# First full version of the fused layernorm, causal attention, projection and SiLU-gate kernel, hand-synchronised on five engines

A Trainium2 kernel in raw Bass, reviewed for correctness before it was run.

## The reference

~~~python
import numpy as np
import jax
import jax.numpy as jnp
def _softmax(x, axis=-1):
    return jax.nn.softmax(x, axis=axis)
def _gelu(x):
    return jax.nn.gelu(x, approximate=True)
def _silu(x):
    return jax.nn.silu(x)
def _sigmoid(x):
    return jax.nn.sigmoid(x)
def _layernorm(x, axis=-1, eps=1e-05):
    m = jnp.mean(x, axis=axis, keepdims=True)
    v = jnp.var(x, axis=axis, keepdims=True)
    return (x - m) / jnp.sqrt(v + eps)
def _scatter_add(tgt, idx, src, axis=0):
    return tgt.at[idx].add(src)
def _segment_sum(src, seg, n):
    return jax.ops.segment_sum(src, seg, n)
kernel_name = 'mk_recurrent_d1_jaxref_r8_bbd420'
def setup_inputs(seed: int=0):
    np.random.seed(seed)
    _w = jnp.asarray
    def _L0_attn_setup():
        import jax, jax.numpy as jnp
        import numpy as np
        B, S, E, H, Dh = (2, 256, 128, 16, 64)
        key = jax.random.key(seed)
        ks = jax.random.split(key, 8)
        w = 0.02
        return {'x': jax.random.normal(ks[0], (B, S, E), jnp.float32), 'Wq': jax.random.normal(ks[1], (H, Dh, E), jnp.float32) * w, 'bq': jax.random.normal(ks[2], (H, Dh), jnp.float32) * w, 'Wk': jax.random.normal(ks[3], (H, Dh, E), jnp.float32) * w, 'bk': jax.random.normal(ks[4], (H, Dh), jnp.float32) * w, 'Wv': jax.random.normal(ks[5], (H, Dh, E), jnp.float32) * w, 'bv': jax.random.normal(ks[6], (H, Dh), jnp.float32) * w, 'proj': jax.random.normal(ks[7], (H * Dh, E), jnp.float32) * w}
    _L0_attn_in = _L0_attn_setup()
    def _L0_ffn_setup():
        import jax, jax.numpy as jnp
        import numpy as np
        INT4_QMAX = 7.0
        def simulate_quantize_int4(w):
            scale = jnp.max(jnp.abs(w)) / INT4_QMAX
            q = jnp.clip(jnp.round(w / scale), -8.0, 7.0)
            return q * scale
        key = jax.random.key(seed)
        k_x, k_w, k_bias, k_a, k_b = jax.random.split(key, 5)
        d_in, features, rank = (128, 128, 16)
        x = jax.random.normal(k_x, (4, 1024, d_in), dtype=jnp.float32)
        kernel = jax.random.normal(k_w, (d_in, features), dtype=jnp.float32)
        bias = jax.random.normal(k_bias, (features,), dtype=jnp.float32)
        a = jax.random.normal(k_a, (d_in, rank), dtype=jnp.float32) * (1.0 / np.sqrt(d_in))
        b = jax.random.normal(k_b, (rank, features), dtype=jnp.float32) * 0.01
        return {'x': x, 'kernel': kernel, 'bias': bias, 'a': a, 'b': b}
    _L0_ffn_in = _L0_ffn_setup()
    _d = {'L0_attn_x': _L0_attn_in['x'], 'L0_attn_Wq': _L0_attn_in['Wq'], 'L0_attn_bq': _L0_attn_in['bq'], 'L0_attn_Wk': _L0_attn_in['Wk'], 'L0_attn_bk': _L0_attn_in['bk'], 'L0_attn_Wv': _L0_attn_in['Wv'], 'L0_attn_bv': _L0_attn_in['bv'], 'L0_attn_proj': _L0_attn_in['proj'], 'L0_ffn_kernel': _L0_ffn_in['kernel'], 'L0_ffn_bias': _L0_ffn_in['bias'], 'L0_ffn_a': _L0_ffn_in['a'], 'L0_ffn_b': _L0_ffn_in['b']}
    _x0 = _d['L0_attn_x']
    _d['L0_attn_x'] = jax.random.normal(jax.random.fold_in(jax.random.key(seed), 1), (4, 1024, 128), dtype=_x0.dtype)
    del _x0
    return _d
def reference(L0_attn_x, L0_attn_Wq, L0_attn_bq, L0_attn_Wk, L0_attn_bk, L0_attn_Wv, L0_attn_bv, L0_attn_proj, L0_ffn_kernel, L0_ffn_bias, L0_ffn_a, L0_ffn_b):
    def _L0_attn_ref(x, Wq, bq, Wk, bk, Wv, bv, proj):
        import jax, jax.numpy as jnp
        import numpy as np
        B, S, E, H, Dh = (2, 256, 128, 16, 64)
        b, s, e = x.shape
        h, dh, _ = Wq.shape
        scale = jnp.sqrt(jnp.asarray(dh, x.dtype))
        q = jnp.einsum('bse,hde->bhsd', x, Wq) + bq[None, :, None, :]
        k = jnp.einsum('bse,hde->bhsd', x, Wk) + bk[None, :, None, :]
        v = jnp.einsum('bse,hde->bhsd', x, Wv) + bv[None, :, None, :]
        causal = jnp.triu(jnp.ones((s, s), bool), 1)
        scores = jnp.einsum('bhsd,bhtd->bhst', q, k) / scale
        scores = jnp.where(causal[None, None], -jnp.inf, scores)
        att = jax.nn.softmax(scores, axis=-1) / scale
        z = jnp.einsum('bhst,bhtd->bhsd', att, v)
        z = z.reshape(b, s, h * dh)
        return z @ proj
    def _L0_ffn_ref(x, kernel, bias, a, b):
        import jax, jax.numpy as jnp
        import numpy as np
        INT4_QMAX = 7.0
        def simulate_quantize_int4(w):
            scale = jnp.max(jnp.abs(w)) / INT4_QMAX
            q = jnp.clip(jnp.round(w / scale), -8.0, 7.0)
            return q * scale
        w = simulate_quantize_int4(kernel)
        y = jnp.einsum('bsd,df->bsf', x, w) + bias
        lora = jnp.einsum('bsr,rf->bsf', jnp.einsum('bsd,dr->bsr', x, a), b)
        return y + lora
    x = L0_attn_x
    xn = _layernorm(x, axis=-1)
    s = _L0_attn_ref(xn, L0_attn_Wq, L0_attn_bq, L0_attn_Wk, L0_attn_bk, L0_attn_Wv, L0_attn_bv, L0_attn_proj)
    g = _silu(_L0_ffn_ref(xn, L0_ffn_kernel, L0_ffn_bias, L0_ffn_a, L0_ffn_b))
    x = x + s * g
    return x
_drawn_inputs = setup_inputs
def setup_inputs(seed=0):
    import zlib
    import numpy as np
    out = dict(_drawn_inputs(seed))
    spreads = {}
    factors = {'L0_attn_Wq': 8.0,
     'L0_attn_bq': 8.0,
     'L0_attn_Wk': 8.0,
     'L0_attn_bk': 8.0,
     'L0_attn_Wv': 4.568,
     'L0_attn_bv': 4.16,
     'L0_attn_proj': 3.116,
     'L0_ffn_kernel': 3.774,
     'L0_ffn_bias': 8.0,
     'L0_ffn_a': 8.0,
     'L0_ffn_b': 8.0}
    for name, (base, spread) in spreads.items():
        noise = np.random.default_rng([zlib.crc32(name.encode()), seed]).standard_normal(out[name].shape)
        drawn = base * np.exp(spread * noise) if base else spread * noise
        out[name] = jnp.asarray(drawn.astype(out[name].dtype))
    for name, factor in factors.items():
        out[name] = (out[name] * factor).astype(out[name].dtype)
    return out
~~~

## The kernel

A first version; none has passed the check yet.

The kernel computes x + attention(layernorm(x)) * silu(quantised FFN + LoRA) with every intermediate kept on chip. It walks 32 units (8 head pairs by 4 batches) as one software pipeline whose item order is shared by all engines, and a device loop covers units 1 to 28. Precision comes from splitting float32r operands into hi and lo parts. The row maximum is folded into the score matmul through an extra ones/-max row, and the softmax denominator comes from an extra V column. Cumulative semaphores with computed targets order all buffers, and output tiles are double-buffered.

~~~python
import concourse.bass as bass
from concourse import mybir
from contextlib import ExitStack
F32 = mybir.dt.float32
F32R = mybir.dt.float32r
ALU = mybir.AluOpType
ACT = mybir.ActivationFunctionType
AX = mybir.AxisListType
P = 128
B, S, E = 4, 1024, 128
H, D = 16, 64
HP = H // 2
T = S // P
HALF = 4 * P
R = 16
EPS = 1e-5
SCALE = float(D) ** 0.5
QMAX, QMIN = 7.0, -8.0
ROUND = 1.5 * 2.0 ** 23
LOW = -3.0e38
PIECES = [[(0, 0, 4)], [(1, 1, 3), (3, 3, 1)], [(2, 2, 2)],
          [(0, 4, 4)], [(1, 4, 4)], [(2, 4, 4)], [(3, 4, 4)], [(4, 4, 4)], [(5, 5, 3), (7, 7, 1)], [(6, 6, 2)]]
NPC = len(PIECES)
FIRST_OF, LAST_OF = {0: 0, 1: 3}, {0: 2, 1: 9}
MASKED = [k for k in range(NPC) if any(j == s for j, s, _ in PIECES[k])]
MAXES = [(i, 0, P * (i + 1), True) for i in range(4)]
for _i in range(4, T):
    MAXES += [(_i, 0, HALF, False), (_i, HALF, P * (_i - 3), True)]
NMX = len(MAXES)
LAG = 2
SLOTS = 4
UNITS = B * HP
BODY = range(1, 1 + B)
LOOPS = (UNITS - 1) // B
REST = range(1 + B * LOOPS, UNITS)
def unit_items(u):
    items = []
    for k in range(2 * NPC):
        items.append(("score", u, k))
        if k >= LAG:
            items.append(("pv", u, k - LAG))
        elif u:
            items.append(("pv", u - 1, 2 * NPC + k - LAG))
        if k == 1:
            items.append(("maxT", u, 1))
        if k == 3 and u:
            items.append(("zT", u - 1, 1))
        if k == 6 and u:
            items.append(("proj", u - 1, 0))
        if k == 16:
            items.append(("zT", u, 0))
        if u % B == 0 and k == 9:
            items.append(("gate", u, 0))
        if u % B == 1 and k == 2:
            items.append(("gateT", u - 1, 0))
        if u + 1 < UNITS:
            if k < 4:
                items.append(("qk", u + 1, k))
            if k in (4, 5):
                items.append(("v", u + 1, k - 4))
            if 7 <= k < 19:
                items += [("max", u + 1, n) for n in range(2 * (k - 7), 2 * (k - 6))]
            if k == 14:
                items.append(("maxT", u + 1, 0))
        if u % B == 2 and u + 2 < UNITS and k in (8, 10):
            items.append(("w", u + 2, (k - 8) // 2))
    return items
PRE = [("w", 0, 0), ("w", 0, 1)] + [("qk", 0, n) for n in range(4)] + [("v", 0, 0), ("v", 0, 1)]
PRE += [("max", 0, n) for n in range(2 * NMX)] + [("maxT", 0, 0)]
TAIL = [("pv", UNITS - 1, 2 * NPC - 2), ("pv", UNITS - 1, 2 * NPC - 1), ("zT", UNITS - 1, 1), ("proj", UNITS - 1, 0)]
TURN_KINDS = ("qk", "v", "maxT", "zT", "proj", "w", "gate", "gateT")
TURNS = [x for x in PRE + [y for u in range(UNITS) for y in unit_items(u)] + TAIL if x[0] in TURN_KINDS]
LOOP_TURN = TURNS.index(next(x for x in unit_items(1) if x[0] in TURN_KINDS))
PERIOD = sum(x[0] in TURN_KINDS for u in BODY for x in unit_items(u))
assert PERIOD % 2 == 0
PER_PAIR = ("w", "gate", "gateT")
def attention_kernel(nc, x, Wq, bq, Wk, bk, Wv, bv, proj, kern, bias, lora_a, lora_b, out):
    x_t = x.rearrange("b (t p) e -> p (b t) e", p=P)
    w_rows = [w.rearrange("h d e -> (h d) e") for w in (Wq, Wk, Wv)]
    b_cols = [w.rearrange("h d -> d h") for w in (bq, bk)]
    bv_row = bv.rearrange("h d -> (h d)").rearrange("(a n) -> a n", a=1)
    ctx = ExitStack()
    with ctx:
        def sb(name, shape, dt=F32):
            return ctx.enter_context(nc.sbuf_tensor(name, shape, dt))
        x_sb = sb("x_sb", [P, B * T, E])
        xn = sb("xn", [P, B * T, E])
        gate_sb = sb("gate_sb", [P, B, E])
        out_sb = sb("out_sb", [P, 2, E])
        xT_hi = sb("xT_hi", [P, B * S], F32R)
        xT_lo = sb("xT_lo", [P, B * S], F32R)
        w_nat = sb("w_nat", [P, 3, E])
        wT_hi = sb("wT_hi", [P, 3 * P], F32R)
        wT_lo = sb("wT_lo", [P, 3 * P], F32R)
        b_all = sb("b_all", [D, 2, H])
        b_act = sb("b_act", [D, 2, 2])
        b_dve = sb("b_dve", [D, 2, 2])
        bv_all = sb("bv_all", [P, H * D])
        bv_cur = sb("bv_cur", [P, P])
        pj = sb("pj", [P, HP * E])
        QA = sb("QA", [P, 2, 2, S], F32R)
        KA = sb("KA", [P, 2, 2, S], F32R)
        QB = sb("QB", [D + 1, 2, 2, S], F32R)
        KB = sb("KB", [D + 1, 2, 2, S], F32R)
        V = sb("V", [P, 2, T, 2, D + 1])
        probs = sb("probs", [P, SLOTS, HALF])
        z = sb("z", [P, 4, 2, P])
        zT = sb("zT", [P, 8, 2, D])
        mx = sb("mx", [P, 2, 12])
        neg_max = sb("neg_max", [T, 2, P], F32R)
        rden = sb("rden", [P, 4])
        causal = sb("causal", [P, HALF])
        ident = sb("ident", [P, P])
        gw_hi = sb("gw_hi", [P, P], F32R)
        gw_lo = sb("gw_lo", [P, P], F32R)
        g_bias = sb("g_bias", [P, 1])[:, :]
        g_exp = sb("g_exp", [P, HALF])
        g_den = sb("g_den", [P, HALF])
        gT = sb("gT", [P, HALF])
        stats = probs[:, 0, 0:B * T * 6].rearrange("p (t k) -> p t k", k=6)
        mv = probs[:, 1, 0:B * T * 2].rearrange("p (t k) -> p t k", k=2)
        kw = probs[:, 2, 0:P]
        kw_q = probs[:, 2, P:2 * P]
        kw_sum = probs[:, 2, 2 * P:3 * P]
        la = z[:, 0, 0, 0:R]
        laT = z[0:R, 0, 1, :]
        lb = z[0:R, 1, 0, :]
        kmax = z[:, 1, 1, 0:8]
        minus_half = z[:, 2, 0, 0:T]
        ones_row = z[0:1, 2, 1, :]
        kmax_row = z[0:1, 3, 0, 0:8]
        bank = [ctx.enter_context(nc.psum_tensor(f"bank{i}", [P, HALF], F32)) for i in range(8)]
        score_ps, max_ps, z_ps, turn_ps = bank[0:2], bank[2:4], bank[4:6], bank[6:8]
        count = {}
        def sem(name, per, pair=False, weight=1, lead=0):
            count[name] = (ctx.enter_context(nc.semaphore(name)), per, pair, weight, lead)
            return name
        scores_ready = sem("scores_ready", 2 * NPC)
        probs_used = sem("probs_used", 2 * NPC)
        maxes_ready = sem("maxes_ready", 2 * NMX)
        turns = dict(qk=4, v=2, maxT=2, zT=2, proj=1, w=2, gate=1, gateT=1)
        turn_ready = {k: sem(f"{k}_ready", n, pair=k in PER_PAIR) for k, n in turns.items()}
        probs_ready = sem("probs_ready", 2 * NPC)
        hi_ready = sem("hi_ready", 4 * 2)
        zT_copied = sem("zT_copied", 2)
        w_hi_ready = sem("w_hi_ready", 2, pair=True)
        g_abs_ready = sem("g_abs_ready", 1, pair=True)
        g_exp_ready = sem("g_exp_ready", 1, pair=True)
        gate_stored = sem("gate_stored", 1, pair=True)
        lo_ready = sem("lo_ready", 4)
        v_stored = sem("v_stored", 2)
        maxes_used = sem("maxes_used", 2 * NMX)
        mx_ready = sem("mx_ready", 2)
        neg_max_ready = sem("neg_max_ready", 2)
        rden_ready = sem("rden_ready", 4)
        z_stored = sem("z_stored", 4)
        gated = sem("gated", 1, lead=1)
        out_ready = sem("out_ready", 1)
        w_lo_ready = sem("w_lo_ready", 2, pair=True)
        g_steps = sem("g_steps", 5, pair=True)
        gT_ready = sem("gT_ready", 1, pair=True)
        masked_ready = sem("masked_ready", 2 * len(MASKED))
        qA_filled = sem("qA_filled", 1, weight=16)
        kB_filled = sem("kB_filled", 1, weight=16)
        max_row = [sem(f"max_row{h}", 1, weight=16) for h in range(2)]
        w_loaded = sem("w_loaded", 3, pair=True, weight=16)
        out_written = sem("out_written", 1, weight=16, lead=2)
        def inc(ins, name):
            ins.then_inc(count[name][0], count[name][3])
        def wait(eng, name, hp, u, n):
            s, per, pair, weight, lead = count[name]
            fixed = ((u // B if pair else u) * per + n + lead) * weight
            if isinstance(hp, int):
                assert hp == 0
                if fixed > 0:
                    eng.wait_ge(s, fixed)
            else:
                assert fixed > 0, (name, u, n)
                eng.wait_ge(s, hp * ((1 if pair else B) * per * weight) + fixed)
        def freed(turn):
            kind, u, n = turn
            name = {"qk": lo_ready, "v": v_stored, "maxT": neg_max_ready, "zT": zT_copied, "proj": gated,
                    "w": w_lo_ready, "gate": g_steps, "gateT": gate_stored}[kind]
            return name, u, n + 1
        def turn_bank(turn):
            return turn_ps[(TURNS.index(turn) - LOOP_TURN) % 2]
        def run(eng, item):
            for x in PRE + unit_items(0):
                item(0, *x)
            with eng.Fori(0, LOOPS) as hp:
                for u in BODY:
                    for x in unit_items(u):
                        item(hp, *x)
            for u in REST:
                for x in unit_items(u):
                    item(0, *x)
            for x in TAIL:
                item(0, *x)
        s_x = [ctx.enter_context(nc.semaphore(f"x_loaded{b}")) for b in range(B)]
        names = ("consts_loaded", "pj_loaded", "gw_loaded", "ident_zero", "ident_ready", "causal_ready", "ones_ready", "pow_ready", "var_eps_done",
                 "fixed_ready", "stats_done", "mv_done", "rstd_done", "xn_done", "xnT_ready", "xT_hi_ready",
                 "xT_lo_ready", "kmax_ready", "kmaxT_ready", "kmax_row_ready", "kmax_all_ready",
                 "laT_ready", "laT_copied", "ab_ready", "gw_step", "gw_ready", "max_seen", "probs_seen",)
        s = {n: ctx.enter_context(nc.semaphore(n)) for n in names}
        block = ctx.enter_context(nc.Block())
        @block.sync
        def _(sp):
            sp.dma_start(x_sb[:, 0:T, :], x_t[:, 0:T, :]).then_inc(s_x[0], 16)
            sp.dma_start(b_all[:, 0, :], b_cols[0], allow_slow_non_contiguous=True).then_inc(s["consts_loaded"], 16)
            sp.dma_start(b_all[:, 1, :], b_cols[1], allow_slow_non_contiguous=True).then_inc(s["consts_loaded"], 16)
            sp.dma_start(bv_all[:, :], bv_row.partition_broadcast(P)).then_inc(s["consts_loaded"], 16)
            for b in range(1, B):
                sp.dma_start(x_sb[:, b * T:(b + 1) * T, :], x_t[:, b * T:(b + 1) * T, :]).then_inc(s_x[b], 16)
            sp.dma_start(pj[:, :].rearrange("p (c e) -> p c e", e=E), proj.rearrange("(c p) e -> p c e", p=P)).then_inc(s["pj_loaded"], 16)
            def item(hp, kind, u, n):
                par = u % 2
                if (kind, n) == ("qk", 1):
                    wait(sp, hi_ready, hp, u, 4)
                    inc(sp.dma_start(QA[D:P, par, :, :].bitcast(F32), QA[0:D, par, :, :].bitcast(F32)), qA_filled)
                elif (kind, n) == ("qk", 3):
                    wait(sp, hi_ready, hp, u, 8)
                    inc(sp.dma_start(KB[0:D, par, :, :].bitcast(F32), KA[0:D, par, :, :].bitcast(F32)), kB_filled)
                elif kind == "maxT":
                    wait(sp, neg_max_ready, hp, u, n + 1)
                    inc(sp.dma_start(QB[D:D + 1, par, n, :].bitcast(F32), neg_max[:, n, :].bitcast(F32)), max_row[n])
                elif kind == "proj":
                    wait(sp, out_ready, hp, u, 1)
                    inc(sp.dma_start(out[u % B, bass.ds((hp + u // B) * P, P), :], out_sb[:, par, :]), out_written)
            sp.sem_inc(count[out_written][0], 2 * 16)
            run(sp, item)
            wait(sp, out_written, 0, UNITS, 0)
        @block.gpsimd
        def _(pool):
            def load_pair(pair):
                for i, w in enumerate(w_rows):
                    inc(pool.dma_start(w_nat[:, i, :], w[bass.ds(pair * P, P), :]), w_loaded)
            load_pair(0)
            pool.dma_start(kw, kern).then_inc(s["gw_loaded"], 16)
            pool.dma_start(la, lora_a).then_inc(s["gw_loaded"], 16)
            pool.dma_start(lb, lora_b).then_inc(s["gw_loaded"], 16)
            pool.dma_start(g_bias, bias.rearrange("(p a) -> p a", a=1)).then_inc(s["gw_loaded"], 16)
            pool.memset(minus_half, -0.5).then_inc(s["pow_ready"], 1)
            pool.memset(ident[:, :], 0.0).then_inc(s["ident_zero"], 1)
            pool.memset(causal[:, :], 0.0).then_inc(s["ident_zero"], 1)
            pool.wait_ge(s["ident_zero"], 2)
            pool.affine_select(out=ident[:, :], in_=ident[:, :], compare_op=ALU.not_equal, fill=1.0, base=0,
                               pattern=[[-1, P]], channel_multiplier=1).then_inc(s["ident_ready"], 1)
            pool.affine_select(out=causal[:, HALF - P:HALF], in_=causal[:, HALF - P:HALF], compare_op=ALU.is_ge,
                               fill=LOW, base=0, pattern=[[-1, P]], channel_multiplier=1).then_inc(s["causal_ready"], 1)
            pool.memset(ones_row, 1.0).then_inc(s["ones_ready"], 1)
            for par in range(2):
                pool.memset(V[:, par, :, :, D:D + 1], SCALE).then_inc(s["fixed_ready"], 1)
            pool.wait_ge(s["pow_ready"], 1)
            for b in range(B):
                var = mv[:, b * T:(b + 1) * T, 1]
                pool.wait_ge(s["var_eps_done"], b + 1)
                pool.tensor_tensor(out=var, in0=var, in1=minus_half, op=ALU.pow).then_inc(s["rstd_done"], 1)
            def item(hp, kind, u, n):
                if kind == "w" and n == 1:
                    wait(pool, turn_ready["w"], hp, u, 2)
                    load_pair((hp + u // B + 1) % HP)
                elif kind == "score" and n % NPC in MASKED:
                    segments = PIECES[n % NPC]
                    slot = probs[:, n % SLOTS, :].rearrange("p (t n) -> p t n", n=P)
                    diag = slot[:, 0::3, :] if len(segments) == 2 else slot[:, 0:1, :]
                    wait(pool, probs_ready, hp, u, n + 1)
                    pool.sem_inc(s["probs_seen"], 1)
                    inc(pool.affine_select(out=diag, in_=diag, compare_op=ALU.is_ge, fill=0.0, base=0,
                                           pattern=[[0, len(segments)], [1, P]], channel_multiplier=-1), masked_ready)
            run(pool, item)
            wait(pool, w_loaded, 0, UNITS, 3)
        @block.scalar
        def _(act):
            for n in range(2 * B):
                act.wait_ge(s["xnT_ready"], n + 1)
                nc.scalar.activation(xT_hi[:, n * HALF:(n + 1) * HALF], bank[n][:, :], ACT.Copy
                                     ).then_inc(s["xT_hi_ready"], 1)
            act.wait_ge(s["consts_loaded"], 48)
            act.wait_ge(s["gw_loaded"], 64)
            def item(hp, kind, u, n):
                turn, par = (kind, u, n), u % 2
                if kind == "score":
                    wait(act, scores_ready, hp, u, n + 1)
                    wait(act, probs_used, hp, u, n + 1 - SLOTS)
                    cols = P * sum(w for _, _, w in PIECES[n % NPC])
                    inc(nc.scalar.activation(probs[:, n % SLOTS, 0:cols], score_ps[n % 2][:, 0:cols], ACT.Exp,
                                             scale=1.0 / SCALE), probs_ready)
                elif kind == "qk":
                    which, half = n // 2, n % 2
                    wait(act, turn_ready[kind], hp, u, n + 1)
                    if u % B == 0 and n == 0:
                        wait(act, w_hi_ready, hp, u, 2)
                    for h in range(2):
                        dst = (QA, KA)[which][0:D, par, h, half * HALF:(half + 1) * HALF]
                        inc(nc.scalar.activation(dst, turn_bank(turn)[h * D:(h + 1) * D, :], ACT.Identity,
                                                 bias=b_act[:, which, h:h + 1]), hi_ready)
                elif kind == "zT":
                    wait(act, turn_ready[kind], hp, u, n + 1)
                    if n == 0:
                        wait(act, turn_ready["proj"], hp, u, 0)
                    for tp in range(2):
                        row = (2 * n + tp) * 16
                        src = turn_bank(turn)[:, tp * 2 * P:(tp + 1) * 2 * P].rearrange("p (h a c) -> p c h a", h=2, c=8)
                        ins = nc.scalar.copy(zT[:, :, :, row:row + 16], src)
                    inc(ins, zT_copied)
                elif kind == "w":
                    wait(act, turn_ready[kind], hp, u, n + 1)
                    cols = slice(0, 2 * P) if n == 0 else slice(2 * P, 3 * P)
                    if n == 0:
                        wait(act, hi_ready, hp, u, 0)
                        nc.scalar.copy(b_act[:, :, :], b_all[:, :, bass.ds((hp + u // B) * 2, 2)])
                    inc(nc.scalar.activation(wT_hi[:, cols], turn_bank(turn)[:, 0:cols.stop - cols.start], ACT.Copy),
                        w_hi_ready)
                elif kind == "gate":
                    wait(act, turn_ready[kind], hp, u, 1)
                    wait(act, gT_ready, hp, u, 0)
                    inc(nc.scalar.activation(g_exp[:, :], turn_bank(turn)[:, :], ACT.Abs, bias=g_bias), g_abs_ready)
                    wait(act, g_abs_ready, hp, u, 1)
                    inc(nc.scalar.activation(g_exp[:, :], g_exp[:, :], ACT.Exp, scale=-1.0), g_exp_ready)
                elif kind == "gateT":
                    wait(act, turn_ready[kind], hp, u, 1)
                    wait(act, gated, hp, u, 0)
                    inc(nc.scalar.copy(gate_sb[:, :, :], turn_bank(turn)[:, :].rearrange("p (t e) -> p t e", t=4)),
                        gate_stored)
            run(act, item)
        @block.vector
        def _(dve):
            dve.sem_inc(count[gated][0], 1)
            for b in range(B):
                dve.wait_ge(s_x[b], 16)
                for t in range(b * T, (b + 1) * T):
                    nc.vector.bn_stats(stats[:, t, :], x_sb[:, t, :]).then_inc(s["stats_done"], 1)
                for t in range(b * T, (b + 1) * T):
                    dve.wait_ge(s["stats_done"], t + 1)
                    nc.vector.bn_aggr(mv[:, t, :], stats[:, t, :]).then_inc(s["mv_done"], 1)
                dve.wait_ge(s["mv_done"], (b + 1) * T)
                nc.vector.tensor_scalar(mv[:, b * T:(b + 1) * T, 1], mv[:, b * T:(b + 1) * T, 1], EPS, None,
                                        ALU.add).then_inc(s["var_eps_done"], 1)
                dve.wait_ge(s["rstd_done"], b + 1)
                for t in range(b * T, (b + 1) * T):
                    nc.vector.tensor_scalar(xn[:, t, :], x_sb[:, t, :], mv[:, t, 0:1], mv[:, t, 1:2],
                                            ALU.subtract, ALU.mult).then_inc(s["xn_done"], 1)
            for n in range(2 * B):
                cols = slice(n * HALF, (n + 1) * HALF)
                dve.wait_ge(s["xT_hi_ready"], n + 1)
                nc.vector.tensor_tensor(out=xT_lo[:, cols], in0=bank[n][:, :], in1=xT_hi[:, cols].bitcast(F32),
                                        op=ALU.subtract).then_inc(s["xT_lo_ready"], 1)
            step = [0]
            def then(ins):
                step[0] += 1
                ins.then_inc(s["gw_step"], 1)
                dve.wait_ge(s["gw_step"], step[0])
            dve.wait_ge(s["gw_loaded"], 64)
            nc.vector.tensor_reduce(kmax[:, 0:1], kw, AX.X, ALU.max, apply_absolute_value=True
                                    ).then_inc(s["kmax_ready"], 1)
            dve.wait_ge(s["kmaxT_ready"], 1)
            nc.vector.reduce_max(kmax_row[0:1, 0:1], bank[0][0:1, 0:P], AX.X).then_inc(s["kmax_row_ready"], 1)
            dve.wait_ge(s["laT_ready"], 1)
            nc.vector.tensor_copy(laT, bank[2][0:R, 0:P]).then_inc(s["laT_copied"], 1)
            dve.wait_ge(s["kmax_all_ready"], 1)
            then(nc.vector.tensor_scalar(kmax[:, 1:2], bank[1][:, 0:1], 1.0 / QMAX, None, ALU.mult))
            then(nc.vector.reciprocal(kmax[:, 2:3], kmax[:, 1:2]))
            then(nc.vector.tensor_scalar(kw_q, kw, kmax[:, 2:3], None, ALU.mult))
            then(nc.vector.tensor_scalar(kw_q, kw_q, ROUND, -ROUND, ALU.add, ALU.add))
            then(nc.vector.tensor_scalar(kw_q, kw_q, QMIN, QMAX, ALU.max, ALU.min))
            dve.wait_ge(s["ab_ready"], 1)
            then(nc.vector.scalar_tensor_tensor(out=kw_sum, in0=kw_q, scalar=kmax[:, 1:2], in1=bank[3][:, 0:P],
                                                op0=ALU.mult, op1=ALU.add))
            then(nc.vector.tensor_copy(gw_hi[:, :], kw_sum))
            nc.vector.tensor_tensor(out=gw_lo[:, :], in0=kw_sum, in1=gw_hi[:, :].bitcast(F32), op=ALU.subtract
                                    ).then_inc(s["gw_ready"], 1)
            for par in range(2):
                nc.vector.memset(KB[D:D + 1, par, :, :].bitcast(F32), 1.0).then_inc(s["fixed_ready"], 1)
            dve.wait_ge(s["causal_ready"], 1)
            dve.wait_ge(s["fixed_ready"], 4)
            def row_max(hp, u, n):
                h, (i, _, keys, diagonal) = n // NMX, MAXES[n % NMX]
                col = i if diagonal else T + i - 4
                ps = max_ps[n % 2][:, 0:keys]
                if n % NMX == 0:
                    wait(dve, turn_ready["maxT"], hp, u, h + 1 - 2)
                wait(dve, maxes_ready, hp, u, n + 1)
                if diagonal:
                    dve.sem_inc(s["max_seen"], 1)
                    ins = nc.vector.tensor_tensor_reduce(out=ps, in0=ps, in1=causal[:, HALF - keys:HALF], scale=1.0,
                                                         scalar=LOW, op0=ALU.add, op1=ALU.max,
                                                         accum_out=mx[:, h, col:col + 1])
                else:
                    ins = nc.vector.reduce_max(mx[:, h, col:col + 1], ps, AX.X)
                inc(ins, maxes_used)
                if n % NMX == NMX - 1:
                    wait(dve, maxes_used, hp, u, n + 1)
                    inc(nc.vector.tensor_tensor(out=mx[:, h, 4:8], in0=mx[:, h, 4:8], in1=mx[:, h, 8:12], op=ALU.max),
                        mx_ready)
            def store_z(hp, u, h, half):
                ps = z_ps[half][:, 0:4 * (D + 1)].rearrange("p (t c) -> p t c", t=4)
                n = h * 2 + half + 1
                wait(dve, probs_used, hp, u, h * NPC + LAST_OF[half] + 1)
                inc(nc.vector.reciprocal(rden[:, :], ps[:, :, D]), rden_ready)
                if h == 0:
                    wait(dve, turn_ready["zT"], hp, u, half + 1 - 2)
                wait(dve, rden_ready, hp, u, n)
                for tp in range(2):
                    ins = nc.vector.tensor_tensor(
                        out=z[:, 2 * half + tp, h, :].rearrange("p (c d) -> p c d", c=2),
                        in0=ps[:, 2 * tp:2 * tp + 2, 0:D],
                        in1=rden[:, 2 * tp:2 * tp + 2].unsqueeze(2).to_broadcast([P, 2, D]), op=ALU.mult)
                inc(ins, z_stored)
            def item(hp, kind, u, n):
                turn, par = (kind, u, n), u % 2
                if kind == "pv" and n % NPC in (LAST_OF[0], LAST_OF[1]):
                    store_z(hp, u, n // NPC, int(n % NPC == LAST_OF[1]))
                elif kind == "max":
                    row_max(hp, u, n)
                elif kind == "qk":
                    which, half = n // 2, n % 2
                    cols = slice(half * HALF, (half + 1) * HALF)
                    wait(dve, hi_ready, hp, u, 2 * (n + 1))
                    if u % B == 0 and n == 0:
                        wait(dve, w_lo_ready, hp, u, 2)
                    for h in range(2):
                        hi = (QA, KA)[which][0:D, par, h, cols]
                        lo = (QB[0:D, par, h, cols], KA[D:P, par, h, cols])[which]
                        ins = nc.vector.scalar_tensor_tensor(out=lo, in0=turn_bank(turn)[h * D:(h + 1) * D, :],
                                                             scalar=b_dve[:, which, h:h + 1], in1=hi.bitcast(F32),
                                                             op0=ALU.add, op1=ALU.subtract)
                    inc(ins, lo_ready)
                elif kind == "v":
                    wait(dve, turn_ready[kind], hp, u, n + 1)
                    dst = V[:, par, 4 * n:4 * n + 4, :, 0:D]
                    inc(nc.vector.tensor_tensor(
                        out=dst, in0=turn_bank(turn)[:, :].rearrange("p (t h d) -> p t h d", t=4, h=2),
                        in1=bv_cur[:, :].rearrange("p (h d) -> p h d", h=2).unsqueeze(1).to_broadcast([P, 4, 2, D]),
                        op=ALU.add), v_stored)
                elif kind == "maxT":
                    wait(dve, turn_ready[kind], hp, u, n + 1)
                    wait(dve, max_row[n], hp, u, 0)
                    inc(nc.vector.tensor_scalar(neg_max[:, n, :], turn_bank(turn)[0:T, 0:P], -1.0, None, ALU.mult),
                        neg_max_ready)
                elif kind == "proj":
                    wait(dve, turn_ready[kind], hp, u, 1)
                    wait(dve, gate_stored, hp, u, 1)
                    wait(dve, out_written, hp, u, -1)
                    inc(nc.vector.tensor_tensor(out=out_sb[:, par, :], in0=turn_bank(turn)[:, 0:E],
                                                in1=gate_sb[:, u % B, :], op=ALU.mult), gated)
                    wait(dve, gated, hp, u, 1)
                    inc(nc.vector.tensor_tensor(out=out_sb[:, par, :], in0=out_sb[:, par, :],
                                                in1=x_sb[:, bass.ds(u % B * T + hp + u // B, 1), :], op=ALU.add),
                        out_ready)
                elif kind == "w":
                    cols = slice(0, 2 * P) if n == 0 else slice(2 * P, 3 * P)
                    pair = hp + u // B
                    if n == 0:
                        wait(dve, v_stored, hp, u - 1, 2)
                        nc.vector.tensor_copy(b_dve[:, :, :], b_all[:, :, bass.ds(pair * 2, 2)])
                        nc.vector.tensor_copy(bv_cur[:, :], bv_all[:, bass.ds(pair * P, P)])
                    wait(dve, w_hi_ready, hp, u, n + 1)
                    inc(nc.vector.tensor_tensor(out=wT_lo[:, cols], in0=turn_bank(turn)[:, 0:cols.stop - cols.start],
                                                in1=wT_hi[:, cols].bitcast(F32), op=ALU.subtract), w_lo_ready)
                elif kind == "gate":
                    wait(dve, g_exp_ready, hp, u, 1)
                    wait(dve, turn_ready["gateT"], hp, u, 0)
                    inc(nc.vector.tensor_scalar(gT[:, :], turn_bank(turn)[:, :], g_bias, None, ALU.add), g_steps)
                    inc(nc.vector.tensor_scalar(g_den[:, :], g_exp[:, :], 1.0, None, ALU.add), g_steps)
                    wait(dve, g_steps, hp, u, 2)
                    inc(nc.vector.scalar_tensor_tensor(out=g_exp[:, :], in0=gT[:, :], scalar=0.0, in1=g_exp[:, :],
                                                       op0=ALU.is_ge, op1=ALU.max), g_steps)
                    inc(nc.vector.reciprocal(g_den[:, :], g_den[:, :]), g_steps)
                    wait(dve, g_steps, hp, u, 4)
                    inc(nc.vector.tensor_tensor(out=gT[:, :], in0=gT[:, :], in1=g_exp[:, :], op=ALU.mult), g_steps)
                    wait(dve, g_steps, hp, u, 5)
                    inc(nc.vector.tensor_tensor(out=gT[:, :], in0=gT[:, :], in1=g_den[:, :], op=ALU.mult), gT_ready)
            dve.wait_ge(s["consts_loaded"], 48)
            run(dve, item)
        @block.tensor
        def _(pe):
            mm = nc.tensor.matmul
            pe.wait_ge(s["ident_ready"], 1)
            for n in range(2 * B):
                pe.wait_ge(s["xn_done"], (n + 1) * 4)
                for i in range(4):
                    last = nc.tensor.transpose(bank[n][:, i * P:(i + 1) * P], xn[:, n * 4 + i, :], ident[:, :])
                last.then_inc(s["xnT_ready"], 1)
            pe.wait_ge(s["xT_lo_ready"], 1)
            pe.wait_ge(s["kmax_ready"], 1)
            nc.tensor.transpose(bank[0][0:1, 0:P], kmax[:, 0:1], ident[:, :]).then_inc(s["kmaxT_ready"], 1)
            pe.wait_ge(s["xT_lo_ready"], 3)
            nc.tensor.transpose(bank[2][0:R, 0:P], la, ident[:, :]).then_inc(s["laT_ready"], 1)
            pe.wait_ge(s["kmax_row_ready"], 1)
            pe.wait_ge(s["ones_ready"], 1)
            mm(bank[1][:, 0:1], ones_row, kmax_row[0:1, 0:1], start=True, stop=True).then_inc(s["kmax_all_ready"], 1)
            pe.wait_ge(s["laT_copied"], 1)
            pe.wait_ge(s["xT_lo_ready"], 4)
            mm(bank[3][:, 0:P], laT, lb, start=True, stop=True).then_inc(s["ab_ready"], 1)
            pe.wait_ge(s["xT_lo_ready"], 2 * B)
            pe.wait_ge(s["gw_ready"], 1)
            pe.wait_ge(s["fixed_ready"], 4)
            pe.wait_ge(s["pj_loaded"], 16)
            def three(out, w_hi, w_lo, m_hi, m_lo, **kw):
                mm(out, w_hi, m_hi, start=True, stop=False, **kw)
                mm(out, w_hi, m_lo, start=False, stop=False, **kw)
                return mm(out, w_lo, m_hi, start=False, stop=True, **kw)
            def item(hp, kind, u, n):
                turn, b, par = (kind, u, n), u % B, u % 2
                if kind == "score":
                    h, k = n // NPC, n % NPC
                    ps = score_ps[n % 2]
                    if k == 0:
                        wait(pe, max_row[h], hp, u, 1)
                        if h == 0:
                            wait(pe, kB_filled, hp, u, 1)
                    wait(pe, probs_ready, hp, u, n + 1 - 2)
                    at = 0
                    for j, s0, w in PIECES[k]:
                        keys, queries = slice(j * P, (j + 1) * P), slice(s0 * P, (s0 + w) * P)
                        dst = ps[:, at:at + w * P]
                        mm(dst, KA[:, par, h, keys], QA[:, par, h, queries], start=True, stop=False)
                        last = mm(dst, KB[:, par, h, keys], QB[:, par, h, queries], start=False, stop=True)
                        at += w * P
                    inc(last, scores_ready)
                elif kind == "pv":
                    h, k = n // NPC, n % NPC
                    half = int(k >= FIRST_OF[1])
                    first = k == FIRST_OF[half]
                    if n == 0:
                        wait(pe, v_stored, hp, u, 2)
                    if first:
                        wait(pe, z_stored, hp, u, h * 2 + half + 1 - 2)
                    if k in MASKED:
                        wait(pe, masked_ready, hp, u, h * len(MASKED) + MASKED.index(k) + 1)
                    else:
                        wait(pe, probs_ready, hp, u, n + 1)
                    at = 0
                    for j, s0, w in PIECES[k]:
                        i = s0
                        while i < s0 + w:
                            alone = i % 2
                            width = (1 if alone else 2) * P
                            for odd in range(2):
                                c = (i // 2 % 2 * 2 + odd) * (D + 1)
                                dst = z_ps[half][D if alone else 0:P, c:c + D + 1]
                                last = mm(dst, probs[:, n % SLOTS, at + odd:at + width:2], V[:, par, j, h, :],
                                          start=first, stop=j == i or j == i + 1, skip_group_check=True)
                                first = False
                            at += width
                            i += 1 if alone else 2
                    inc(last, probs_used)
                elif kind == "max":
                    h, (i, key0, keys, _) = n // NMX, MAXES[n % NMX]
                    if n == 0:
                        wait(pe, lo_ready, hp, u, 4)
                        wait(pe, qA_filled, hp, u, 1)
                    wait(pe, maxes_used, hp, u, n + 1 - 2)
                    inc(mm(max_ps[n % 2][:, 0:keys], QA[:, par, h, i * P:(i + 1) * P],
                           KA[:, par, h, key0:key0 + keys], start=True, stop=True), maxes_ready)
                else:
                    if TURNS.index(turn) >= 2:
                        name, before, at = freed(TURNS[TURNS.index(turn) - 2])
                        wait(pe, name, hp, before, at)
                    ps = turn_bank(turn)
                    if kind == "qk":
                        which, half = n // 2, n % 2
                        if b == 0 and n == 0:
                            wait(pe, w_lo_ready, hp, u, 2)
                        col0 = b * S + half * HALF
                        w = slice(which * P, (which + 1) * P)
                        last = three(ps[:, :], wT_hi[:, w], wT_lo[:, w], xT_hi[:, col0:col0 + HALF],
                                     xT_lo[:, col0:col0 + HALF])
                    elif kind == "v":
                        for i in range(4):
                            tok = b * S + (4 * n + i) * P
                            last = three(ps[:, i * P:(i + 1) * P], xT_hi[:, tok:tok + P], xT_lo[:, tok:tok + P],
                                         wT_hi[:, 2 * P:3 * P], wT_lo[:, 2 * P:3 * P])
                    elif kind == "maxT":
                        wait(pe, mx_ready, hp, u, n + 1)
                        last = nc.tensor.transpose(ps[0:T, 0:P], mx[:, n, 0:T], ident[:, :])
                    elif kind == "zT":
                        wait(pe, z_stored, hp, u, 2 + n + 1)
                        for tp in range(2):
                            for h in range(2):
                                c = (tp * 2 + h) * P
                                last = nc.tensor.transpose(ps[:, c:c + P], z[:, 2 * n + tp, h, :], ident[:, :])
                    elif kind == "proj":
                        wait(pe, zT_copied, hp, u, 2)
                        for c in range(8):
                            last = mm(ps[:, 0:E], zT[:, c, :, :].rearrange("p h a -> p (h a)"),
                                      pj[:, c * E:(c + 1) * E], start=c == 0, stop=c == 7)
                    elif kind == "w":
                        if n == 0:
                            wait(pe, w_loaded, hp, u, 3)
                        for i in (0, 1) if n == 0 else (2,):
                            c = (i % 2) * P
                            last = nc.tensor.transpose(ps[:, c:c + P], w_nat[:, i, :], ident[:, :])
                    elif kind == "gate":
                        rows = bass.ds((hp + u // B) * P, P)
                        last = three(ps[:, :], gw_hi[:, :], gw_lo[:, :],
                                     xT_hi[:, :].rearrange("p (b s) -> p b s", b=B)[:, :, rows],
                                     xT_lo[:, :].rearrange("p (b s) -> p b s", b=B)[:, :, rows])
                    elif kind == "gateT":
                        wait(pe, gT_ready, hp, u, 1)
                        for i in range(4):
                            last = nc.tensor.transpose(ps[:, i * P:(i + 1) * P], gT[:, i * P:(i + 1) * P], ident[:, :])
                    inc(last, turn_ready[kind])
            run(pe, item)
_INS = ["L0_attn_x", "L0_attn_Wq", "L0_attn_bq", "L0_attn_Wk", "L0_attn_bk", "L0_attn_Wv", "L0_attn_bv",
        "L0_attn_proj", "L0_ffn_kernel", "L0_ffn_bias", "L0_ffn_a", "L0_ffn_b"]
def kernel(**inputs):
    import numpy as _np
    import concourse.bacc as _bacc
    from concourse import mybir as _mybir
    from concourse.bass_utils import run_bass_kernel_spmd as _run
    nc = _bacc.Bacc("TRN2", target_bir_lowering=False, num_devices=1)
    arrays, args = {}, []
    for name in _INS:
        a = _np.ascontiguousarray(inputs[name])
        arrays[f"in_{name}_dram"] = a
        args.append(nc.dram_tensor(f"in_{name}_dram", a.shape, _mybir.dt.from_np(a.dtype), kind="ExternalInput").ap())
    args.append(nc.dram_tensor("out_dram", (B, S, E), _mybir.dt.float32, kind="ExternalOutput").ap())
    attention_kernel(nc, *args)
    r = _run(nc, [arrays], core_ids=[0])
    return r.results[0]["out_dram"]
~~~

## The check

The check is the build for the chip, then a run in the instruction-level simulator with its race detector on. The run must end, and the outputs must be finite and agree with the reference within bounds. The ways it can end:

A. it passes
B. a data race: two accesses to the same memory (SBUF, PSUM or DRAM) that nothing orders, a PSUM bank conflict among them
C. a semaphore race: a wait that different increments can meet, or an increment or clear that is not ordered with a wait and can change what the wait sees
D. deadlock or hang: instructions wait on each other for ever, whether the build finds the cycle, the simulator stops, or the run times out
E. NaN or inf turns up in an output or on the way
F. wrong values: finite, but they differ from the reference by more than the check allows
G. a read of memory that was never written or still holds another tile's data, or an access out of bounds
H. the build refuses the kernel: no space, an operand or instruction that the hardware rules do not allow, or a check of the builder such as low-precision accumulation
I. the chip stops the program with an error

## The review, before the run

**Output DMAs (least trusted).** `out_sb` has two slots and a single semaphore, `out_written`, with `lead=2` preset by `sp.sem_inc(..., 2 * 16)`. Before writing its slot, DVE does `wait(dve, out_written, hp, u, -1)`, which is (u+1)*16.
- At u=2 the target is 48, meant to say that the DMA of unit 0 has landed.
- By then SP may have issued DMA 0 and DMA 1. DMA 1 needs only `out_ready` of unit 1, and unit 1's own wait (32) was met by the preset.
- Nothing makes DMA 0 complete before DMA 1 is issued. The value is 32 + d0 + d1, so the count alone does not say which DMA supplied 48.
- If parts of both supplied it, DVE would overwrite slot 0 while DMA 0 may still read it.
- The pattern repeats for every u ≥ 2: by the count alone, any u-1 of u issued DMAs meet the target.

The Trainium skill's "DMA: Bandwidth & Descriptors" says completion is not FIFO per issuing engine and asks for one semaphore per in-flight slot. The x loads obey this with `s_x[b]`; this stream does not.

**Other DMA semaphores: safe.**
- `qA_filled` and `kB_filled`: PE waits for unit u before the qk work that leads to the next DMA.
- `max_row[h]`: DVE waits for the previous DMA before rewriting `neg_max`.
- `w_loaded`: three DMAs, waited only as a full set, and the next set follows `w_ready`. The closing total is 27*16, matching 9 loads.
- `consts_loaded` (48) and `gw_loaded` (64) are waited only at their totals.

**Loop counts.** LOOPS=7 covers units 1–28, and REST is 29–31. The body has 48 turns, so bank parity holds. The last two turns of unit 0 and unit 4 correspond, so `TURNS[index-2]` stays valid across trips. All symbolic targets have fixed > 0; `gated` and `out_written` get this from their leads.

**PSUM.**
- Score banks are guarded by `probs_ready`, max banks by `maxes_used`, z banks by `z_stored`, and turn banks by `freed`.
- ACT and DVE reads of one turn bank are serialised by `hi_ready`, `w_hi_ready` and `g_exp_ready`.
- In pv only the first matmul per bank uses `start`. Later column groups find clear bits and overwrite, and the odd-tile pieces cover whole quadrants 2 and 3.

**Reuse of SBUF.**
- QA, KA, QB, KB and V are parity-buffered. Rewrites follow a PE turn that comes after the last read.
- `z` waits for `zT_ready`, `zT` for `proj_ready`, and `gate_sb` for `gated`.
- The preamble aliases in `probs` and `z` are dead before the main stores.
- `rden` is rewritten without a wait on its previous read. In most units another DVE wait orders this; in unit 31, between pv 9 and pv 12, only DVE program order does. That is a same-engine write after read, so a small doubt.

**Deadlock.** The engines follow one item order. Tracing k=0..19 plus PRE and TAIL found no wait on a later item of the waiting engine.

**Layout.** Query 256*pair + 16a + 2c + odd goes to row 16*pair + a and projection chunk c, which matches the reference's untransposed reshape. Masks keep key ≤ query on diagonal tiles. The V column of 8 supplies the second division by scale.

**Numerics.** The rounded maximum cancels in the softmax. Masked exponents stay finite before the select. Magic-number rounding is half-to-even, and the SiLU identity is right.

**Build.** SBUF use is about 179 KiB per partition, inside the usable 208. About 69 semaphores are used. Two operand shapes are less certain: `x_sb[:, bass.ds(...,1), :]` is [P,1,E] against [P,E], and the DMA from `neg_max` is [8,128] into [1,1024].

Chances: A 31%, B 8%, C 36%, D 4%, E 1%, F 5%, G 2%, H 12%, I 1%.
Forecast: C.

## The result

The version failed with a data race.

~~~text
RaceCondition: Single-core race (core 0)
WRITE(rden) without proper synchronization with prior op READ(rden) which is DVE instruction #2368, but this WRITE is only synchronized with DVE instructions through #2367.
Prior Instruction I-3170 : DVE TensorTensor wait:S[rden_ready]>=126 out=[dt.float32@z_set+512:[[1024, 128], [1, 128]]] in=[dt.float32@bank5_set:[[512, 128], [65, 2], [1, 64]], dt.float32@rden_set:[[4, 128], [1, 2], [0, 64]]] op=AluOpType.mult 
Current Instruction I-3173 : DVE Reciprocal wait:S[probs_used]>=633 out=[dt.float32@rden_set:[[4, 128], [1, 4]]] in=[dt.float32@bank4_set+64:[[512, 128], [65, 4]]]  update:S[rden_ready]++1
~~~

## The repair

A later version passed the same check. Against the failing version:

~~~diff
--- before.py
+++ after.py
@@ -108,7 +108,7 @@
         zT = sb("zT", [P, 8, 2, D])
         mx = sb("mx", [P, 2, 12])
         neg_max = sb("neg_max", [T, 2, P], F32R)
-        rden = sb("rden", [P, 4])
+        rden = sb("rden", [P, 2, 4])
         causal = sb("causal", [P, HALF])
         ident = sb("ident", [P, P])
         gw_hi = sb("gw_hi", [P, P], F32R)
@@ -225,6 +225,7 @@
                     inc(sp.dma_start(QB[D:D + 1, par, n, :].bitcast(F32), neg_max[:, n, :].bitcast(F32)), max_row[n])
                 elif kind == "proj":
                     wait(sp, out_ready, hp, u, 1)
+                    wait(sp, out_written, hp, u, 0)
                     inc(sp.dma_start(out[u % B, bass.ds((hp + u // B) * P, P), :], out_sb[:, par, :]), out_written)
             sp.sem_inc(count[out_written][0], 2 * 16)
             run(sp, item)
@@ -396,7 +397,7 @@
                 ps = z_ps[half][:, 0:4 * (D + 1)].rearrange("p (t c) -> p t c", t=4)
                 n = h * 2 + half + 1
                 wait(dve, probs_used, hp, u, h * NPC + LAST_OF[half] + 1)
-                inc(nc.vector.reciprocal(rden[:, :], ps[:, :, D]), rden_ready)
+                inc(nc.vector.reciprocal(rden[:, half, :], ps[:, :, D]), rden_ready)
                 if h == 0:
                     wait(dve, turn_ready["zT"], hp, u, half + 1 - 2)
                 wait(dve, rden_ready, hp, u, n)
@@ -404,7 +405,7 @@
                     ins = nc.vector.tensor_tensor(
                         out=z[:, 2 * half + tp, h, :].rearrange("p (c d) -> p c d", c=2),
                         in0=ps[:, 2 * tp:2 * tp + 2, 0:D],
-                        in1=rden[:, 2 * tp:2 * tp + 2].unsqueeze(2).to_broadcast([P, 2, D]), op=ALU.mult)
+                        in1=rden[:, half, 2 * tp:2 * tp + 2].unsqueeze(2).to_broadcast([P, 2, D]), op=ALU.mult)
                 inc(ins, z_stored)
             def item(hp, kind, u, n):
                 turn, par = (kind, u, n), u % 2
~~~

## Which parts matter

Each of these was run through the same check:

- only the part of the repair at lines 111 to 111 (from `rden = sb("rden", [P, 4])`) of the failing version: was refused by the build ("AssertionError: reciprocal free size mismatch: AP[0] has 8 elements per partition, AP[1] has 4 elements per partition /   line 474, in _: run(dve, item) /   line 189, in run: item(0, *x)")
- only the part of the repair at lines 399 to 399 (from `inc(nc.vector.reciprocal(rden[:, :], ps[:, :, D]), rden_ready)`) of the failing version: was refused by the build ("IndexError: too many indices for AP: access pattern is 2-dimensional, but 3 were indexed /   line 474, in _: run(dve, item) /   line 189, in run: item(0, *x)")
- only the part of the repair at lines 407 to 407 (from `in1=rden[:, 2 * tp:2 * tp + 2].unsqueeze(2).to_broadcast([P, 2, D]), o`) of the failing version: was refused by the build ("IndexError: too many indices for AP: access pattern is 2-dimensional, but 3 were indexed /   line 474, in _: run(dve, item) /   line 189, in run: item(0, *x)")
- the repair without its part at lines 111 to 111 (from `rden = sb("rden", [P, 4])`) of the failing version: was refused by the build ("IndexError: too many indices for AP: access pattern is 2-dimensional, but 3 were indexed /   line 475, in _: run(dve, item) /   line 189, in run: item(0, *x)")
- the repair without its part at lines 228 to 228 (from `inc(sp.dma_start(out[u % B, bass.ds((hp + u // B) * P, P), :], out_sb[`) of the failing version: failed with a semaphore race ("SemaphoreRace: DVE (I-3185) waits for semaphore $136 out_written >= 512, which can be met by SP (I-203) (incremented it to 512) and also by SP (I-209) (incremented it to 528): on hardware the wait may pass after either.")
- the repair without its part at lines 399 to 399 (from `inc(nc.vector.reciprocal(rden[:, :], ps[:, :, D]), rden_ready)`) of the failing version: was refused by the build ("AssertionError: reciprocal free size mismatch: AP[0] has 8 elements per partition, AP[1] has 4 elements per partition /   line 475, in _: run(dve, item) /   line 189, in run: item(0, *x)")

## Why

**The fault.** `rden = sb("rden", [P, 4])` is one buffer. Every `store_z` call writes it with `nc.vector.reciprocal(rden[:, :], ps[:, :, D])`, and two `tensor_tensor` multiplies then read it. DVE waits on `rden_ready` before those reads. Nothing in `store_z` makes the next reciprocal wait for them.

**Reading the message.**
- `rden_ready` counts 4 per unit, and 126 = 31*4 + 2. The reader is therefore unit 31, h=0, half=1 (pv 9). `bank5` is `z_ps[1]`, and `z_set+512` is the `tp=0` multiply.
- `probs_used` counts 20 per unit, and 633 = 31*20 + 10 + 2 + 1. The writer is therefore unit 31, h=1, half=0 (pv 12).

**What DVE knows at that write.**
- PE's pv 10 waits for `z_stored` 31*4 + 1 = 125, which is the (0,0) store. The `probs_used` wait passes that knowledge to DVE.
- DVE's own wait for `rden_ready` 126 covers the (0,1) reciprocal. This fits "through #2367".
- PE waits for `z_stored` 126 only at pv 13, after pv 12. The (0,1) multiplies, beginning at #2368, are uncovered.

**Why only unit 31.** In units 0 to 30, DVE has `max` items for the next unit between pv 9 and pv 12. One of them is n=11, which waits on DVE's own `maxes_used`, an increment issued after the reads. Unit 31 has no next unit.

Its other transitions inside the unit are covered:
- pv 2 to pv 9 by the `gated` wait in `proj` at k=6;
- pv 12 to pv 19 by PE's `zT` wait for `z_stored` 127.

**The repair.** `rden` becomes `[P, 2, 4]`, indexed by `half`. A slot is now rewritten two stores later, not one. PE's existing `wait(pe, z_stored, hp, u, h * 2 + half + 1 - 2)` at the first pv of each half already demands exactly the store two back. DVE's `probs_used` wait carries that to the reciprocal. This is a real ordering in every unit, with no new wait, so it is a cure and not a silencer.

The changes at lines 111, 399 and 407 form one edit. Each alone was refused by the build, as was the repair without 111 or without 399. The repair without only 407 was not run.

**The other line.** `wait(sp, out_written, hp, u, 0)` has no part in the `rden` race; it cures a second fault. Without it, the `rden` edit alone fails: "DVE (I-3185) waits for semaphore $136 out_written >= 512, which can be met by SP (I-203) (incremented it to 512) and also by SP (I-209) (incremented it to 528)".

DVE's target is (u+1)*16, so 512 is unit 31. With the preset of 32, DMA k ends at 32 + 16*(k+1), so the two are the DMAs of units 29 and 30. The new wait has SP hold DMA 30 until 512 is reached, so only DMA 29 can supply it. Unit 31's `proj` lies in `TAIL`, after pv 12, so the `rden` race was reported first.

**Not settled.** Earlier units use the same `out_written` scheme, yet the failing run got to unit 31 with no report of it; why is not shown. The line at 228 alone was not run; by the code above the `rden` race would remain. A DVE wait on `z_stored` before the reciprocal should also order it (not run).

## On a chip

Nothing shown measures this same-engine write after read on a chip. The Trainium skill's "VectorE: DVE Perf Modes" says the next op ordinarily waits for the pipe to empty but that an op that is not held starts earlier, and its measured same-engine failures are reads after writes. Harm from the `rden` overlap is therefore possible but unproven, and may be only the checker's objection.

## The review in hindsight

The review named the cause and chose another letter. It wrote that `rden` "is rewritten without a wait on its previous read" and that "in unit 31, between pv 9 and pv 12, only DVE program order does". That is the reported pair exactly.

The wrong step followed: "That is a same-engine write after read, so a small doubt". It judged, without further argument, that DVE program order would probably satisfy the race detector, and gave B only 8%. The code hints otherwise. In `w`, DVE waits on its own `v_stored` before it rewrites `bv_cur`, and ACT waits on its own `hi_ready` before it rewrites `b_act`; both guard a same-engine write after read. Counting `z_stored` confirms the gap the review saw: PE demands 125 before pv 10 and 126 only at pv 13, so no semaphore proves to a write after pv 12 that the (0,1) reads are done.

The chosen fault was real. The run without line 228 fails on `out_written`. One point stays open. "The pattern repeats for every u ≥ 2" is too wide: the tool's report is for 512, which is unit 31, and the earlier units ran without one; why is not shown. Because they did, the order inside unit 31 decided the letter: its `proj` sits in `TAIL`, behind pv 12.

## What to carry to other kernels

In a hand-synchronised pipeline, look for same-engine write-after-read on single-slot scratch, and look hardest at the last trips, where the items that gave ordering by accident drop out. Program order on one engine did not satisfy this race detector, so name the semaphore that proves the last read is done. Giving scratch the same number of slots as the bank it serves can let the bank's existing guard cover it; check that the guard's semaphore is raised after the scratch's last read and that the rewriting engine waits behind that guard. For output DMAs that share one cumulative semaphore, check whether a later DMA can be issued before the one being waited for has landed; the Trainium skill's "DMA: Bandwidth & Descriptors" explains that a shared count does not tell which DMA landed.
